# A change to a kernel

A Trainium2 kernel in Tile for eight cores. Each change is traced through the code before it is run; then its result is given, and at the end why.

## The inputs

From the reference program:

~~~python
kernel_name = 'mk_seq_postln_d2_jaxref_r8_f10104'
~~~

The reference program's inputs, by name, type and shape, before any split over the cores:

~~~text
L0_attn_hidden_states: bfloat16 [2, 1024, 256]
L0_attn_Wqkv_w: bfloat16 [4096, 256]
L0_attn_Wqkv_b: bfloat16 [4096]
L0_attn_lambda_q1: bfloat16 [128]
L0_attn_lambda_k1: bfloat16 [128]
L0_attn_lambda_q2: bfloat16 [128]
L0_attn_lambda_k2: bfloat16 [128]
L0_attn_subln_w: bfloat16 [256]
L0_attn_out_w: bfloat16 [256, 2048]
L0_attn_out_b: bfloat16 [256]
L0_ffn_W1: bfloat16 [1024, 256]
L0_ffn_W2: bfloat16 [256, 1024]
L0_ffn_W3: bfloat16 [1024, 256]
L1_attn_Wq: bfloat16 [256, 256]
L1_attn_bq: bfloat16 [256]
L1_attn_Wk: bfloat16 [256, 256]
L1_attn_bk: bfloat16 [256]
L1_attn_Wv: bfloat16 [256, 256]
L1_attn_bv: bfloat16 [256]
L1_attn_Wo: bfloat16 [256, 256]
L1_attn_bo: bfloat16 [256]
L1_ffn_w12: bfloat16 [8, 256, 256]
L1_ffn_w3: bfloat16 [8, 256, 128]
L1_ffn_router_w: bfloat16 [8, 256]
L1_ffn_expert_bias: bfloat16 [8]
L1_ffn_sw1: bfloat16 [1024, 256]
L1_ffn_sw2: bfloat16 [1024, 256]
L1_ffn_sw3: bfloat16 [256, 1024]
~~~

## The kernel

This version passes the check below. Parts that the changes do not touch are left out, as marked.

~~~python
import math
import numpy as np
import concourse.bass as bass
from concourse import mybir
from concourse.libnrt import (
    PhysicalAddress,
    get_dma_mask_from_physical,
    logical_to_physical_core_id,
)
BF = mybir.dt.bfloat16
HF = mybir.dt.float16
F32 = mybir.dt.float32
# ... lines 13 to 15 left out
POOL = mybir.EngineType.Pool
# ... lines 17 to 55 left out
def kernel(tc, ins, outs):
# ... lines 57 to 90 left out
        for ht in range(4):
# ... lines 92 to 106 left out
    with ExitStack() as es:
        wp = es.enter_context(tc.sbuf_pool(name="wp", bufs=1))
        sm = es.enter_context(tc.sbuf_pool(name="sm", bufs=3))
        wk = es.enter_context(tc.sbuf_pool(name="wk", bufs=2))
        l0_stack = ExitStack()
        l0 = l0_stack.enter_context(tc.sbuf_pool(name="l0", bufs=1))
        l0_psum = ExitStack()
        pS = es.enter_context(tc.psum_pool(name="pS", bufs=2))
        pO = l0_psum.enter_context(tc.psum_pool(name="pO", bufs=3))
        pX = l0_psum.enter_context(tc.psum_pool(name="pX", bufs=1))
        def S_tile():
            return pS.tile([128, 2, 512], F32, name="ps_s", tag="s")
        pool = {}
        def O_tile():
            return pool["o"].tile([128, 512], F32, name="ps_o", tag="o")
        pool["o"], pool["x"] = pO, pX
        T = nc.sync.dma_start_transpose
        wq = ins["L0_attn_Wqkv_w"]
        xT = [l0.tile([128, 2, 512], BF, name=f"xT{t}") for t in range(2)]
        wkT = l0.tile([128, 2, 256], BF, name="wkT")
        wqT = l0.tile([128, 2, 512], BF, name="wqT")
        wvT = l0.tile([128, 2, 256], BF, name="wvT")
        outwT = l0.tile([128, 4, 256], BF, name="outwT")
        w1T = wp.tile([128, 2, 1024], BF, name="w1T")
        w3T = wp.tile([128, 2, 1024], BF, name="w3T")
        w2T = l0.tile([128, 8, 256], BF, name="w2T")
        sw1T = wp.tile([128, 2, 1024], BF, name="sw1T")
        sw2T = wp.tile([128, 2, 1024], BF, name="sw2T")
        sw3T = wp.tile([128, 8, 256], BF, name="sw3T")
        w12T = wp.tile([128, 2, 2048], BF, name="w12T")
        we3T = wp.tile([128, 1, 2048], BF, name="we3T")
# ... lines 138 to 161 left out
        ident, m0, hadt = (ct[:, 128 * i : 128 * i + 128] for i in range(3))
# ... lines 163 to 174 left out
        cl = wp.tile([128, 384 + 1024 + 12], HF, name="cl")
        G(out=cl[:], in_=d_late[:, :])
        cd = wp.tile([128, 1376], HF, name="cd")
        G(cd[:], d_dyn[bass.ds(g_po * 128, 128), :])
        wqr = wp.tile([128, 2, 256], BF, name="wqr")
        wkr = wp.tile([128, 2, 256], BF, name="wkr")
        wvr = wp.tile([128, 2, 256], BF, name="wvr")
        wor = wp.tile([128, 2, 256], BF, name="wor")
        for f, t_, n in ((G, wqr, "Wq"), (G, wkr, "Wk"), (D, wvr, "Wv"), (D, wor, "Wo")):
            f(out=t_[:], in_=ins["L1_attn_" + n][:, :].rearrange("(a p) n -> p a n", p=128))
        bqk = wp.tile([128, 6], BF, name="bqk")
        for i, n in enumerate(("bq", "bk", "bv")):
            D(out=bqk[:, 2 * i : 2 * i + 2], in_=ins["L1_attn_" + n][:].rearrange("(a p) -> p a", p=128))
        bo = wp.tile([128, 256], BF, name="bo")
        D(out=bo[:], in_=ins["L1_attn_bo"][:].partition_broadcast(128))
        rwT = wp.tile([128, 2, 8], BF, name="rwT")
        for a in range(2):
# ... lines 192 to 201 stand in the diff
        nhalf = wp.tile([128, 1], F32, name="nhalf")
        nc.vector.memset(nhalf[:], -0.5)
        epst = wp.tile([128, 1], F32, name="epst")
# ... lines 205 to 207 left out
        def rsqrt_eps(var, eps, mul=1.0):
            v = sm.tile([128, 1], F32, name="rs_v")
            nc.vector.tensor_scalar(out=v[:], in0=var, scalar1=16.0 * mul, scalar2=16.0 * eps, op0=ALU.mult, op1=ALU.add)
            v4 = sm.tile([128, 1], F32, name="rs_v4")
            nc.vector.tensor_scalar(out=v4[:], in0=var, scalar1=4.0 * mul, scalar2=4.0 * eps, op0=ALU.mult, op1=ALU.add)
# ... lines 213 to 216 left out
            nc.vector.tensor_scalar(out=y[:].bitcast(I32), in0=y[:].bitcast(I32), scalar1=0x5F3759E0, scalar2=None, op0=ALU.add)
# ... lines 218 to 224 left out
        def layernorm(dst, ps, mul=1.0, on_pool=True):
            st = sm.tile([128, 6], F32, name="ln_st")
            nc.vector.bn_stats(out=st[:], in_=ps)
            mv = sm.tile([128, 2], F32, name="ln_mv")
            nc.vector.bn_aggr(out=mv[:], in_=st[:])
            eps = EPS / mul**2
            if on_pool:
                v = sm.tile([128, 1], F32, name="ln_v")
                nc.vector.tensor_scalar(out=v[:], in0=mv[:, 1:2], scalar1=eps, scalar2=None, op0=ALU.add)
                rs = sm.tile([128, 1], F32, name="ln_rs")
                nc.gpsimd.tensor_tensor(out=rs[:], in0=v[:], in1=nhalf[:], op=ALU.pow)
            else:
                rs = rsqrt_eps(mv[:, 1:2], eps)
            nc.vector.tensor_scalar(out=dst, in0=ps, scalar1=mv[:, 0:1], scalar2=rs[:], op0=ALU.subtract, op1=ALU.mult)
        def transposed(src, dst):
            tp = pool["x"].tile([128, 2, 128], HF, name="tp", tag="x")
# ... lines 241 to 260 stand in the diff
        qkvbf = wp.tile([128, 6], F32, name="qkvbf")
        nc.vector.tensor_copy(qkvbf[:], qkvb[:])
        qT = [l0.tile([128, 4, 512], BF, name=f"qT{t}") for t in range(2)]
        kT = [l0.tile([128, 2, 512], BF, name=f"kT{t}") for t in range(2)]
        va = [l0.tile([128, 4, 258], BF, name=f"va{t}") for t in range(2)]
        for t in range(2):
            nc.vector.memset(va[t][:, :, 256:258], 1.0)
        def evac(dst, src, bcol, on_act):
            if on_act:
                nc.scalar.activation(dst, src, AF.Identity, bias=qkvbf[:, bcol : bcol + 1])
            else:
                nc.vector.tensor_scalar(out=dst, in0=src, scalar1=qkvbf[:, bcol : bcol + 1], scalar2=None, op0=ALU.add)
        def proj_k(qb):
            ps = S_tile()
# ... lines 275 to 280 stand in the diff
            ps = S_tile()
            for m in range(2):
                h = 2 * hp + m
                for a in range(2):
                    nc.tensor.matmul(
                        ps[:, m, :],
                        lhsT=wqT[:, a, 128 * h : 128 * h + 128],
                        rhs=xT[qb][:, a, :].rearrange("p (i j c) -> p i c j", i=4, c=4),
# ... lines 289 to 303 stand in the diff
                    in1=vb[:].unsqueeze(1).broadcast_to([128, 2, 256]),
                    op=ALU.add,
# ... lines 306 to 313 stand in the diff
                ps = S_tile()
                for m in range(2):
                    nc.tensor.matmul(
                        ps[:, m, c0:512],
                        lhsT=kT[kt // 4][:, m, 128 * (kt % 4) : 128 * (kt % 4) + 128],
                        rhs=qT[qb][:, 2 * hp + m, c0:512],
                        start=True,
# ... lines 321 to 326 stand in the diff
                        in0=pt[:, :, c0 : c0 + 128],
                        in1=m0.unsqueeze(1).broadcast_to([128, 2, 128]),
                        op=ALU.mult,
                    )
# ... lines 331 to 338 stand in the diff
                om = O_tile()
                o.append(om)
                for kt in range(i + 1):
                    nc.tensor.matmul(
                        om[:, 0:257],
                        lhsT=pts[qb, hp, kt][:, m, col : col + 128],
                        rhs=va[kt // 4][:, kt % 4, 0:257],
                        start=kt == 0,
                        stop=kt == i,
                    )
                nc.vector.reciprocal(rlall[:, i, hp, m : m + 1], om[:, 256:257])
                if m == 1:
                    t2 = sm.tile([128, 256], F32, name="t2")
# ... lines 352 to 360 stand in the diff
            rr = sm.tile([128, 1], F32, name="rr")
            if i >= 4 and hp:
                rr = rsqrt_eps(ss[:], EPS, 1.0 / 256)
            else:
                lg = sm.tile([128, 1], F32, name="lg")
# ... lines 366 to 386 stand in the diff
        cur = bA
        steps = []
        for st, h in enumerate((1, 2, 4)):
            sv = (w2T, bA, bB)[st][:].rearrange("p (n two h) d -> p n two h d", two=2, h=h)
            dv = (bA, bB, bA)[st][:].rearrange("p (n two h) d -> p n two h d", two=2, h=h)
            for n in range(8 // (2 * h)):
                for j in range(h):
                    for o_, op in ((0, ALU.add), (1, ALU.subtract)):
                        steps.append((dv[:, n, o_, j], sv[:, n, 0, j], sv[:, n, 1, j], op))
        def butterfly(n):
            for o_, a_, b_, op in steps[:n]:
                nc.gpsimd.tensor_tensor(out=o_, in0=a_, in1=b_, op=op)
            del steps[:n]
        def fold_w2(a):
            ps = O_tile()
            nc.tensor.matmul(ps[:], lhsT=hadt, rhs=cur[:, 2 * a : 2 * a + 2, :], start=True, stop=True)
            nc.scalar.activation(w2h[:, 2 * a : 2 * a + 2, :], ps[:].rearrange("p (a b) -> p a b", a=2), AF.Copy, scale=1.0 / 64)
        def enter():
            for n_, t_ in enumerate((xT[0], xT[1], wkT, wqT, wvT, outwT, w1T, w3T, w2T, sw1T, sw2T, sw3T, w12T, we3T)):
                nc.gpsimd.tensor_copy(r1[0][0:1, 0, n_ : n_ + 1], t_[0:1, 0, 0:1])
            return es.enter_context(
                tc.collective(replica_groups=GROUPS, shared_outs=[r1[0][:], r1[1][:], G2[0][:], G2[1][:], ev[0][:], ev[1][:]], sems=6)
            )
        def group_send(make):
            for arm in tc.SwitchCoreId([POOL], n=128):
                me = arm.logical % 8
                b0 = me - me % 4
                tg = _rank_targets(arm, range(b0, b0 + 4), 4)
                for pieces in make(me % 4):
                    cc.remote_dma_fused([_transfer(pa, m, sem.sem, src(r % 4), dst) for r, pa, m in tg for sem, src, dst in [pieces]])
        def send_partial(i):
            def make(me):
                yield (
                    cc.sems[i // 4],
                    lambda r: snd[32 * r : 32 * r + 32, i, :],
                    r1[i // 4][32 * (i % 4) : 32 * (i % 4) + 32, me, :],
                )
            group_send(make)
        qkb = wp.tile([128, 2, 4], F32, name="qkb")
# ... lines 426 to 432 stand in the diff
                nc.vector.tensor_copy(qkb[:, :, par::2], ps[:].rearrange("p (n a) -> p n a", n=2))
                pw = O_tile()
                nc.tensor.matmul(pw[:], lhsT=cl[:, 128 + 128 * par : 256 + 128 * par], rhs=wor[:], start=True, stop=True)
                nc.vector.tensor_copy(wop[:, par::2, :], pw[:].rearrange("p (a n) -> p a n", a=2))
            nc.vector.tensor_scalar(out=qkb[:, 0, :], in0=qkb[:, 0, :], scalar1=0.25, scalar2=None, op0=ALU.mult)
            for ht in range(4):
                nc.gpsimd.tensor_scalar(out=qcb[:, ht, :], in0=cd[:, 256 * ht : 256 * ht + 256], scalar1=qkb[:, 0, ht : ht + 1], scalar2=None, op0=ALU.add)
            bvr = wp.tile([128, 2, 128], BF, name="bvr")
            nc.vector.tensor_copy(bvr[:], bqk[:, 4:6].unsqueeze(2).broadcast_to([128, 2, 128]))
            pb = pool["x"].tile([128, 256], F32, name="ps_bv", tag="x")
            for a in range(2):
                nc.tensor.matmul(pb[:], lhsT=bvr[:, a, :], rhs=wor[:, a, :], start=a == 0, stop=a == 1)
            nc.vector.tensor_tensor(out=bvob[:], in0=pb[:], in1=bo[:], op=ALU.add)
        wqp = wp.tile([128, 2, 16, 32], BF, name="wqp")
        wkp = wp.tile([128, 2, 16, 32], BF, name="wkp")
        xob = wp.tile([128, 2, 256], HF, name="xob")
        lself = wp.tile([128, 128], F32, name="lself")
        hmf = wp.tile([128, 12], F32, name="hmf")
        kc = cl[:, 384:1408]
        P_ = nc.gpsimd
        prep = []
        for t_, s_ in ((wqp, wqr), (wkp, wkr)):
            for a in range(2):
                prep.append((P_.memset, t_[:, a], 0.0))
                prep.append((P_.tensor_copy, t_[:, a, :, 0:16], s_[:, a, :].rearrange("p (h d) -> p h d", d=16)))
        prep.append((P_.tensor_copy, lself[:], cl[:, 0:128]))
# ... lines 459 to 464 stand in the diff
            del prep[:n]
        def lambdas():
            lp = wp.tile([128, 2], F32, name="lp")
            lv = lamt[:].rearrange("p (a b) -> p a b", b=2)
            nc.gpsimd.tensor_tensor(out=lp[:].unsqueeze(2), in0=lv[:, :, 0:1], in1=lv[:, :, 1:2], op=ALU.mult)
# ... lines 470 to 472 left out
            nc.scalar.activation(le[:], lps[:], AF.Exp)
            nc.gpsimd.tensor_scalar(out=nlam[:], in0=le[:, 0:1], scalar1=le[:, 1:2], scalar2=LAMBDA_INIT, op0=ALU.subtract, op1=ALU.add)
            subs = wp.tile([128, 2], F32, name="subs")
            nc.gpsimd.tensor_scalar(out=subs[:], in0=subw[:], scalar1=1.0 - LAMBDA_INIT, scalar2=None, op0=ALU.mult)
            for c in range(4):
                nc.gpsimd.tensor_scalar(out=owT[:, c, :], in0=outwT[:, c, :], scalar1=subs[:, c % 2 : c % 2 + 1], scalar2=None, op0=ALU.mult)
        last = {}
        x2b = [None, None]
        x2T = [None, None]
        def ffn_round(h_out, gw, uw, xin, cw=None):
            ps = S_tile()
            for n, w in ((0, gw), (1, uw)):
                for j in range(4):
                    for a in range(2):
# ... lines 487 to 526 stand in the diff
            def make(me):
# ... lines 528 to 647 stand in the diff
        pool["x"] = es.enter_context(tc.psum_pool(name="pX2", bufs=2, reuse_waits="tile"))
        l1 = es.enter_context(tc.sbuf_pool(name="l1", bufs=1, reuse_waits="tile"))
        q2m = [l1.tile([128, 4, 4, 128], HF, name=f"q2m{t}") for t in range(2)]
        k1 = [l1.tile([128, 4, 512], HF, name=f"k1{t}") for t in range(2)]
        def l1_q(t):
            ps = pool["x"].tile([128, 512], F32, name="ps_q", tag="x")
            for ht in range(4):
                for a in range(2):
# ... lines 656 to 661 stand in the diff
            )
            for hr in range(4):
                nc.vector.tensor_scalar(out=q2m[t][:, hr], in0=q2[:], scalar1=hmf[:, hr : hr + 1], scalar2=None, op0=ALU.mult)
        def l1_kv(t):
            G3 = l1.tile([128, 2, 512], HF, name="G3", bufs=2)
            for a in range(2):
                (nc.vector.tensor_copy if a else nc.gpsimd.tensor_copy)(
# ... lines 669 to 687 stand in the diff
                    nc.scalar.copy(dst, src)
        starts = (0, 128, 224, 288)
        mk1 = cd[:, 1024:1344]
        onT = [[l1.tile([128, 2, 128], HF, name=f"onT{t}{g}") for g in range(2)] for t in range(2)]
        rcall = [l1.tile([128, 4, 128], F32, name=f"rcall{t}") for t in range(2)]
        def masked(dst, n):
            m = mk1 if n == 1 else mk1.unsqueeze(1).broadcast_to([128, n, 320])
            nc.vector.tensor_tensor(out=dst, in0=dst, in1=m, op=ALU.mult)
        def l1_score(ps, t, kh, h, base):
            ht, hr = divmod(h, 4)
            for kk in range(4):
                lo = 32 * kk if kh == t else 0
                c0 = base + (starts[kk] if kh == t else 128 * kk)
                nc.tensor.matmul(
                    ps[:, c0 : c0 + 128 - lo], lhsT=k1[kh][:, ht, 128 * kk : 128 * kk + 128], rhs=q2m[t][:, hr, ht, lo:128], start=True, stop=kh != t or h >= STEEP
                )
                if kh == t and h < STEEP:
                    nc.tensor.matmul(ps[:, c0 : c0 + 32], lhsT=ident, rhs=cd[:, 1344:1376], start=False, stop=True)
        def l1_pv(ot, t, kh, h, pt, base, first, last):
            hr = h % 4
            for kk in range(4):
                lo = 32 * kk if kh == t else 0
                c0 = base + (starts[kk] if kh == t else 128 * kk)
                nc.tensor.matmul(
                    ot[:, lo:128],
                    lhsT=v_of(kh, kk, h),
                    rhs=pt[:, c0 : c0 + 128 - lo],
                    start=False,
                    stop=last and hr == 3 and kk == 3,
                    skip_group_check=True,
                )
# ... lines 719 to 754 stand in the diff
        def l1_out(t):
            ps = pool["x"].tile([128, 256], F32, name="ps_r", tag="x")
            nc.tensor.matmul(ps[:], lhsT=ident, rhs=x2b[t][:], start=True, stop=False)
# ... lines 758 to 769 stand in the diff
            se = sm.tile([128, 8], F32, name="se")
            nc.vector.tensor_tensor(out=se[:], in0=sc[:], in1=eb[:], op=ALU.add)
# ... lines 772 to 777 left out
            nc.vector.scalar_tensor_tensor(out=k0[:], in0=hmf[:, 4:12], scalar=mf[:, 0:1], in1=sc[:], op0=ALU.is_equal, op1=ALU.mult)
            k1_ = sm.tile([128, 8], F32, name="k1_")
            nc.vector.scalar_tensor_tensor(out=k1_[:], in0=hmf[:, 4:12], scalar=mf[:, 1:2], in1=sc[:], op0=ALU.is_equal, op1=ALU.mult)
            nc.vector.tensor_tensor(out=k0[:], in0=k0[:], in1=k1_[:], op=ALU.add)
            su = sm.tile([128, 1], F32, name="su")
            nc.vector.reduce_sum(su[:], k0[:], axis=AX.X)
# ... lines 784 to 792 stand in the diff
                x3T[t],
# ... lines 794 to 808 stand in the diff
                x3T[t],
                cws[:],
            )
        def ffn1_down(t):
            py = O_tile()
            nc.tensor.matmul(py[:, 0:256], lhsT=ident2[:], rhs=x3[t][:], start=True, stop=False)
            for j in range(16):
                rhs = sw3T[:, j, :] if j < 8 else we3T[:, 0, 256 * (j - 8) : 256 * (j - 8) + 256]
                nc.tensor.matmul(py[:, 0:256], lhsT=h1[t][:, j, :], rhs=rhs, start=False, stop=j == 15)
            fin = wp.tile([128, 256], BF, name=f"fin{t}")
            layernorm(fin[:], py[:, 0:256], mul=0.5)
            inc = cc.remote_dma_broadcast_einops(ev[t][:], fin[:], remote_sem=cc.sems[4 + t], repeat="R p d -> S p R d")
            cc.wait_inc(cc.sems[4 + t], inc, acquire=[ev[t][:]])
            for b in range(2):
# ... lines 823 to 857 stand in the diff
~~~

## The check

Each version is built for the chip and then run in the instruction-level simulator with its race detector on. The run must end, and the outputs must be finite and agree with the reference within bounds. A version can fail by a data race, a semaphore race, a deadlock, NaN or inf, wrong values, a read of memory that it has not written, or a refusal by the build. The simulator fills memory that was never written with NaN and refuses most reads of bytes that still belong to an earlier tile. Tile gives a tile its slot at its first write; tiles of one tag take their slots in the order in which the code first writes them, while other ready work may be reordered; a deadlock over slots is found when the kernel is built.

## Change 1, to the kernel above

~~~diff
--- before.py
+++ after.py
@@ -192,10 +192,18 @@
             D(out=rwT[:, a, :], in_=ins["L1_ffn_router_w"][:, 128 * a : 128 * a + 128].rearrange("e p -> p e"))
         eb = wp.tile([128, 8], BF, name="eb")
         D(out=eb[:], in_=ins["L1_ffn_expert_bias"][:].partition_broadcast(128))
+        vbase = (0, 672, 768, 128)
+        v1p = [wp.tile([128, 4, 1408], HF, name=f"v1p{t}") for t in range(2)]
+        def v_of(t, kk, h):
+            g, r = divmod(h, 4)
+            w0 = 160 * g + vbase[r] - 32 * r
+            return v1p[t][:, kk, w0 : w0 + 128]
         onesf = wp.tile([128, 128], F32, name="onesf")
         nc.vector.memset(onesf[:], 1.0)
         warm = wp.tile([128, 512], BF, name="warm")
         nc.vector.memset(warm[:], 0.0)
+        for kk in range(4):
+            nc.vector.memset(v1p[0][:, kk], 0.0)
         wps = S_tile()
         for _ in range(9):
             nc.tensor.matmul(wps[:, 0, :], lhsT=warm[:, 0:128], rhs=warm[:], start=True, stop=True)
@@ -241,20 +249,6 @@
             for e in range(2):
                 nc.tensor.transpose(tp[:, e, :], src[:, 128 * e : 128 * e + 128], ident)
             nc.scalar.copy(dst, tp[:])
-        vbase = (0, 672, 768, 128)
-        v1p = [wp.tile([128, 4, 1408], HF, name=f"v1p{t}") for t in range(2)]
-        def v_of(t, kk, h):
-            g, r = divmod(h, 4)
-            w0 = 160 * g + vbase[r] - 32 * r
-            return v1p[t][:, kk, w0 : w0 + 128]
-        for t in range(2):
-            for kk in range(4):
-                (nc.gpsimd if t else nc.vector).memset(v1p[t][:, kk], 0.0)
-            for b0 in vbase:
-                ones = v1p[t][:, :, b0 : b0 + 640].rearrange("p k (g w) -> p k g w", w=160)[:, :, :, 16:17]
-                (nc.gpsimd if t else nc.vector).memset(ones, 1.0)
-        ident2 = wp.tile([128, 128], HF, name="ident2")
-        nc.vector.tensor_scalar(out=ident2[:], in0=ident, scalar1=2.0, scalar2=None, op0=ALU.mult)
         r1 = [wp.tile([128, 4, 256], HF, name=f"r1{t}") for t in range(2)]
         G2 = [wp.tile([128, 4, 2, 128], HF, name=f"G2{t}") for t in range(2)]
         ev = [wp.tile([128, 8, 256], BF, name=f"ev{t}") for t in range(2)]
@@ -275,6 +269,7 @@
             for m in range(2):
                 for a in range(2):
                     nc.tensor.matmul(ps[:, m, :], lhsT=wkT[:, a, 128 * m : 128 * m + 128], rhs=xT[qb][:, a, :], start=a == 0, stop=a == 1)
+            yield
             for m in range(2):
                 evac(kT[qb][:, m, :], ps[:, m, :], 4 + m, False)
         def proj_q(qb, hp):
@@ -289,15 +284,17 @@
                         start=a == 0,
                         stop=a == 1,
                     )
+            yield
             for m in range(2):
                 evac(qT[qb][:, 2 * hp + m, :], ps[:, m, :], 2 * hp + m, m == 0)
-        def proj_v(qb, ihs):
-            for ih in ihs:
+        def proj_v(qb, ih):
+            if True:
                 ps = S_tile()
                 for m in range(2):
                     i = 2 * ih + m
                     for a in range(2):
                         nc.tensor.matmul(ps[:, m, 0:256], lhsT=xT[qb][:, a, 128 * i : 128 * i + 128], rhs=wvT[:, a, :], start=a == 0, stop=a == 1)
+                yield
                 nc.vector.tensor_tensor(
                     out=va[qb][:, 2 * ih : 2 * ih + 2, 0:256],
                     in0=ps[:, :, 0:256],
@@ -306,8 +303,8 @@
                 )
         scale = 128**-0.5
         pts = {}
-        def score(qb, hp, kts):
-            for kt in kts:
+        def score(qb, hp, kt):
+            if True:
                 c0 = max(0, 128 * kt - 512 * qb)
                 pt = l0.tile([128, 2, 512], BF, name="pt", bufs=14)
                 pts[qb, hp, kt] = pt
@@ -321,6 +318,7 @@
                         stop=True,
                     )
                 nc.scalar.activation(pt[:, :, c0:512], ps[:, :, c0:512], AF.Exp, scale=scale)
+                yield
                 if 128 * kt >= 512 * qb:
                     nc.vector.tensor_tensor(
                         out=pt[:, :, c0 : c0 + 128],
@@ -331,8 +329,7 @@
         nlam = wp.tile([128, 1], F32, name="nlam")
         rlall = wp.tile([128, 8, 2, 2], F32, name="rlall")
         oTs = {}
-        ods, obs = {}, {}
-        def pvA(i, hp):
+        def pv(i, hp):
             qb, col = i // 4, 128 * (i % 4)
             o = []
             for m in (1, 0):
@@ -352,9 +349,7 @@
                     nc.vector.tensor_scalar(out=t2[:], in0=om[:, 0:256], scalar1=rlall[:, i, hp, 1:2], scalar2=nlam[:], op0=ALU.mult, op1=ALU.mult)
             od = sm.tile([128, 256], F32, name="od")
             nc.vector.scalar_tensor_tensor(out=od[:], in0=o[1][:, 0:256], scalar=rlall[:, i, hp, 0:1], in1=t2[:], op0=ALU.mult, op1=ALU.subtract)
-            ods[i, hp] = od
-        def pvB(i, hp):
-            od = ods.pop((i, hp))
+            yield
             sq = sm.tile([128, 256], BF, name="sq")
             ss = sm.tile([128, 1], F32, name="ss")
             nc.scalar.activation(sq[:], od[:], AF.Square, accum_out=ss[:])
@@ -366,21 +361,23 @@
                 nc.scalar.activation(lg[:], ss[:], AF.Ln, scale=1.0 / 256, bias=epst[:])
                 nc.scalar.activation(rr[:], lg[:], AF.Exp, scale=-0.5)
             ob = sm.tile([128, 256], HF, name="ob")
+            yield
             nc.vector.tensor_scalar(out=ob[:], in0=od[:], scalar1=rr[:], scalar2=None, op0=ALU.mult)
-            obs[i, hp] = ob
-        def pvC(i, hp):
-            ob = obs.pop((i, hp))
+            yield
             if (i, 0) not in oTs:
                 oTs[i, 0] = l0.tile([128, 4, 128], HF, name="oTs", bufs=5)
             transposed(ob, oTs[i, 0][:, 2 * hp : 2 * hp + 2, :])
+            if hp:
+                yield
+                op = pool["x"].tile([128, 256], F32, name="op", tag="x")
+                for e in range(4):
+                    nc.tensor.matmul(op[:], lhsT=oTs[i, 0][:, e, :], rhs=owT[:, e, :], start=e == 0, stop=e == 3)
+                nc.vector.tensor_copy(snd[:, i, :], op[:])
+                if i >= 4:
+                    send_partial(i)
         snd = l0.tile([128, 8, 256], HF, name="snd")
         owT = l0.tile([128, 4, 256], HF, name="owT")
-        def outproj(i):
-            op = pool["x"].tile([128, 256], F32, name="op", tag="x")
-            for e in range(4):
-                nc.tensor.matmul(op[:], lhsT=oTs[i, 0][:, e, :], rhs=owT[:, e, :], start=e == 0, stop=e == 3)
-            nc.vector.tensor_copy(snd[:, i, :], op[:])
-        es.enter_context(tc.manual_schedule(engines={POOL, mybir.EngineType.PE, mybir.EngineType.Activation}))
+        es.enter_context(tc.manual_schedule(engines={POOL, mybir.EngineType.PE, mybir.EngineType.Activation, mybir.EngineType.DVE}))
         bA = l0.tile([128, 8, 256], HF, name="bA")
         bB = l0.tile([128, 8, 256], HF, name="bB")
         w2h = wp.tile([128, 8, 256], HF, name="w2h")
@@ -426,7 +423,9 @@
         qcb = wp.tile([128, 4, 256], F32, name="qcb")
         wop = wp.tile([128, 4, 256], HF, name="wop")
         bvob = wp.tile([128, 256], F32, name="bvob")
+        ident2 = wp.tile([128, 128], HF, name="ident2")
         def l1_constants():
+            nc.vector.tensor_scalar(out=ident2[:], in0=ident, scalar1=2.0, scalar2=None, op0=ALU.mult)
             for par in range(2):
                 ps = pool["x"].tile([128, 4], F32, name="ps_b", tag="x")
                 nc.tensor.matmul(ps[:], lhsT=cl[:, 128 + 128 * par : 256 + 128 * par], rhs=bqk[:, 0:4], start=True, stop=True)
@@ -459,6 +458,12 @@
         prep.append((P_.tensor_copy, hmf[:], cl[:, 1408:1420]))
         for t in range(2):
             prep.append((lambda o_, a_, b_: P_.tensor_tensor(out=o_, in0=a_, in1=b_, op=ALU.add), xob[:, t, :], xown[:, t, :], outb[:]))
+        for kk in range(4):
+            prep.append((P_.memset, v1p[1][:, kk], 0.0))
+        for t in range(2):
+            for b0 in vbase:
+                ones = v1p[t][:, :, b0 : b0 + 640].rearrange("p k (g w) -> p k g w", w=160)[:, :, :, 16:17]
+                prep.append((P_.memset, ones, 1.0))
         def l1_prep(n):
             for f, *args in prep[:n]:
                 f(*args)
@@ -487,40 +492,54 @@
                         nc.tensor.matmul(ps[:, n, 128 * j : 128 * j + 128], lhsT=w(j, a), rhs=xin[:, a, :], start=a == 0, stop=a == 1)
             th = wk.tile([128, 512], F32, name="th")
             nc.scalar.activation(th[:], ps[:, 0, :], AF.Tanh, scale=0.5)
+            yield
             sg = wk.tile([128, 512], HF, name="sg")
             nc.vector.scalar_tensor_tensor(out=sg[:], in0=th[:], scalar=1.0, in1=ps[:, 0, :], op0=ALU.add, op1=ALU.mult)
             if cw is not None:
                 nc.vector.tensor_tensor(out=sg[:], in0=sg[:], in1=cw, op=ALU.mult)
             nc.vector.tensor_tensor(out=h_out.rearrange("p j t -> p (j t)"), in0=ps[:, 1, :], in1=sg[:], op=ALU.mult)
         x1, x1T, hT, x2 = {}, {}, {}, {}
-        def ffn0_norm(t):
-            ps = pool["x"].tile([128, 256], F32, name="ps_r", tag="x")
-            nc.tensor.matmul(ps[:], lhsT=ident, rhs=xob[:, t, :], start=True, stop=False)
+        def ffn0(t):
+            ps = O_tile()[:, 0:256]
+            nc.tensor.matmul(ps, lhsT=ident, rhs=xob[:, t, :], start=True, stop=False)
             for s in range(4):
-                nc.tensor.matmul(ps[:], lhsT=ident, rhs=r1[t][:, s, :], start=False, stop=s == 3)
+                nc.tensor.matmul(ps, lhsT=ident, rhs=r1[t][:, s, :], start=False, stop=s == 3)
             x1[t] = wk.tile([128, 256], HF, name="x1")
-            layernorm(x1[t][:], ps[:], on_pool=t == 1)
-        def ffn0_turn(t):
+            layernorm(x1[t][:], ps, on_pool=False)
+            yield
+            yield
             x1T[t] = wk.tile([128, 2, 128], HF, name="x1T")
             transposed(x1[t], x1T[t][:])
             hT[t] = wk.tile([128, 8, 128], HF, name="hT")
-        def ffn0_round(t, k):
-            ffn_round(
-                hT[t][:, 4 * k : 4 * k + 4, :],
-                lambda j, a: w1T[:, a, 512 * k + 128 * j : 512 * k + 128 * j + 128],
-                lambda j, a: w3T[:, a, 512 * k + 128 * j : 512 * k + 128 * j + 128],
-                x1T[t],
-            )
-        def ffn0_down(t):
-            ps = pool["x"].tile([128, 256], F32, name="ps_r", tag="x")
-            nc.tensor.matmul(ps[:], lhsT=ident, rhs=x1[t][:], start=True, stop=False)
+            yield
+            rounds = [
+                ffn_round(
+                    hT[t][:, 4 * k : 4 * k + 4, :],
+                    lambda j, a, k=k: w1T[:, a, 512 * k + 128 * j : 512 * k + 128 * j + 128],
+                    lambda j, a, k=k: w3T[:, a, 512 * k + 128 * j : 512 * k + 128 * j + 128],
+                    x1T[t],
+                )
+                for k in range(2)
+            ]
+            next(rounds[0])
+            yield
+            next(rounds[1])
+            next(rounds[0], None)
+            yield
+            next(rounds[1], None)
+            yield
+            ps = O_tile()[:, 0:256]
+            nc.tensor.matmul(ps, lhsT=ident, rhs=x1[t][:], start=True, stop=False)
             for j in range(8):
-                nc.tensor.matmul(ps[:], lhsT=hT[t][:, j, :], rhs=w2h[:, j, :], start=False, stop=j == 7)
+                nc.tensor.matmul(ps, lhsT=hT[t][:, j, :], rhs=w2h[:, j, :], start=False, stop=j == 7)
             x2[t] = wk.tile([128, 256], HF, name="x2")
-            layernorm(x2[t][:], ps[:], on_pool=t == 1)
-        def ffn0_x2T(t):
+            layernorm(x2[t][:], ps, on_pool=False)
+            yield
+            yield
             x2T[t] = wp.tile([128, 2, 128], HF, name=f"x2T{t}")
             transposed(x2[t], x2T[t][:])
+            yield
+            share(t)
         def share(t):
             x2b[t] = wp.tile([128, 256], HF, name=f"x2b{t}")
             nc.gpsimd.tensor_tensor(out=x2b[t][:], in0=x2[t][:], in1=bvob[:], op=ALU.add)
@@ -528,120 +547,70 @@
                 yield (cc.sems[2 + t], lambda r: x2T[t][:], G2[t][:, me, :, :])
             group_send(make)
             cc.wait_inc(cc.sems[2 + t], 16, acquire=[G2[t][:]], expected_ns=3500)
-        proj_k(0)
-        proj_q(0, 0)
-        score(0, 0, [0])
-        proj_q(0, 1)
-        score(0, 0, [1])
-        proj_v(0, [0])
-        score(0, 0, [2])
-        proj_v(0, [1])
-        score(0, 0, [3])
-        score(0, 1, [0])
+        active = []
+        def tick(*new):
+            for g in [*active, *new]:
+                if next(g, g) is g:
+                    if g in active:
+                        active.remove(g)
+                elif g not in active:
+                    active.append(g)
+        def call(f, *args):
+            f(*args)
+            yield
+        def send_first():
+            for i in range(4):
+                send_partial(i)
+            cc.wait_inc(cc.sems[0], 64, acquire=[r1[0][:]])
+            butterfly(24)
+        tick(proj_k(0))
+        tick(proj_q(0, 0))
+        tick()
+        tick(score(0, 0, 0))
+        tick(proj_q(0, 1))
+        tick(score(0, 0, 1))
+        tick(proj_v(0, 0))
+        tick(score(0, 0, 2))
+        tick(proj_v(0, 1))
         lambdas()
-        pvA(0, 0)
-        score(0, 1, [1])
-        pvA(1, 0)
-        score(0, 1, [2])
-        pvB(0, 0)
-        pvA(2, 0)
-        score(0, 1, [3])
-        pvC(0, 0)
-        pvB(1, 0)
-        pvA(3, 0)
-        proj_k(1)
-        pvC(1, 0)
-        pvB(2, 0)
-        pvA(0, 1)
-        proj_q(1, 0)
-        pvC(2, 0)
-        pvB(3, 0)
-        pvA(1, 1)
-        score(1, 0, [0])
-        pvC(3, 0)
-        pvB(0, 1)
-        proj_v(1, [0])
-        pvA(2, 1)
-        score(1, 0, [1])
-        pvC(0, 1)
-        pvB(1, 1)
-        proj_v(1, [1])
-        pvA(3, 1)
-        score(1, 0, [2])
-        outproj(0)
-        pvC(1, 1)
-        pvB(2, 1)
-        score(1, 0, [3])
-        outproj(1)
-        pvC(2, 1)
-        pvB(3, 1)
-        score(1, 0, [4])
-        proj_q(1, 1)
-        outproj(2)
-        pvC(3, 1)
-        pvA(4, 0)
-        score(1, 0, [5])
-        outproj(3)
-        l1_prep(12)
+        l1_prep(99)
+        tick(score(0, 0, 3))
+        tick(score(0, 1, 0), pv(0, 0))
+        tick(score(0, 1, 1), pv(1, 0))
+        tick(score(0, 1, 2), pv(2, 0))
+        tick(score(0, 1, 3), pv(3, 0))
+        tick(proj_k(1), pv(0, 1))
+        tick(proj_q(1, 0), pv(1, 1))
+        tick(score(1, 0, 0), proj_v(1, 0))
+        tick(pv(2, 1), score(1, 0, 1))
+        tick(proj_v(1, 1), pv(3, 1))
+        tick(score(1, 0, 2), proj_q(1, 1))
+        tick(score(1, 0, 3))
+        tick(score(1, 0, 4))
+        tick(pv(4, 0), score(1, 0, 5))
         cc = enter()
-        for i in range(4):
-            send_partial(i)
-        cc.wait_inc(cc.sems[0], 64, acquire=[r1[0][:]])
-        butterfly(24)
-        score(1, 0, [6])
-        pvB(4, 0)
-        pvA(5, 0)
-        score(1, 0, [7])
-        score(1, 1, [0])
-        pvC(4, 0)
-        pvB(5, 0)
-        pvA(6, 0)
-        score(1, 1, [1])
-        score(1, 1, [2])
-        pvC(5, 0)
-        pvB(6, 0)
-        pvA(7, 0)
-        score(1, 1, [3])
-        score(1, 1, [4])
-        pvC(6, 0)
-        pvB(7, 0)
-        pvA(4, 1)
-        score(1, 1, [5])
-        pvC(7, 0)
-        pvA(5, 1)
-        score(1, 1, [6])
-        pvB(4, 1)
-        ffn0_norm(0)
-        score(1, 1, [7])
-        pvC(4, 1)
-        pvB(5, 1)
-        pvA(6, 1)
-        fold_w2(0)
-        fold_w2(1)
-        outproj(4)
-        send_partial(4)
-        pvC(5, 1)
-        pvB(6, 1)
-        ffn0_turn(0)
-        pvA(7, 1)
-        fold_w2(2)
-        fold_w2(3)
-        outproj(5)
-        send_partial(5)
-        pvC(6, 1)
-        pvB(7, 1)
-        ffn0_round(0, 0)
-        outproj(6)
-        send_partial(6)
-        pvC(7, 1)
-        ffn0_round(0, 1)
-        outproj(7)
-        send_partial(7)
+        send_first()
+        tick(pv(5, 0), score(1, 0, 6))
+        tick(score(1, 0, 7))
+        tick(pv(6, 0), score(1, 1, 0))
+        tick(score(1, 1, 1))
+        tick(pv(7, 0), score(1, 1, 2))
+        tick(score(1, 1, 3))
+        tick(score(1, 1, 4))
+        tick(pv(4, 1), score(1, 1, 5))
+        tick(score(1, 1, 6))
+        tick(pv(5, 1), score(1, 1, 7))
+        tick(ffn0(0))
+        tick(call(fold_w2, 0), call(fold_w2, 1))
+        tick(pv(6, 1))
+        tick(call(fold_w2, 2), call(fold_w2, 3))
+        tick(pv(7, 1))
+        tick(call(l1_constants))
+        for _ in range(4):
+            tick()
         cc.wait_inc(cc.sems[1], 64, acquire=[r1[1][:]])
-        ffn0_down(0)
-        l1_constants()
-        ffn0_x2T(0)
-        share(0)
+        while active:
+            tick()
         l0_psum.close()
         l0_stack.close()
         pool["o"] = es.enter_context(tc.psum_pool(name="pO2", bufs=2, reuse_waits="tile"))
@@ -656,6 +625,7 @@
                     nc.tensor.matmul(
                         ps[:, 128 * ht : 128 * ht + 128], lhsT=wqp[:, a, 4 * ht : 4 * ht + 4, :], rhs=x2T[t][:, a, :], start=a == 0, stop=a == 1
                     )
+            yield
             q2 = l1.tile([128, 4, 128], HF, name="q2", bufs=2)
             nc.vector.scalar_tensor_tensor(
                 out=q2[:], in0=ps[:].rearrange("p (h j) -> p h j", h=4), scalar=0.25, in1=qcb[:, :, 128 * t : 128 * t + 128], op0=ALU.mult, op1=ALU.add
@@ -669,19 +639,26 @@
                     G3[:, a, :].rearrange("p (k r j) -> p r k j", r=4, j=32),
                     G2[t][:, :, a, :].rearrange("p r (k j) -> p r k j", j=32),
                 )
-            for ht in range(4):
-                ps = S_tile()[:, 0, :]
-                for a in range(2):
-                    nc.tensor.matmul(ps[:, :], lhsT=wkp[:, a, 4 * ht : 4 * ht + 4, :], rhs=G3[:, a, :], start=a == 0, stop=a == 1)
-                nc.vector.scalar_tensor_tensor(
-                    out=k1[t][:, ht, :], in0=ps[:, :], scalar=qkb[:, 1, ht : ht + 1], in1=kc[:, 512 * t : 512 * t + 512], op0=ALU.add, op1=ALU.add
-                )
+            yield
+            for hh in range(2):
+                ps = S_tile()
+                for n in range(2):
+                    ht = 2 * hh + n
+                    for a in range(2):
+                        nc.tensor.matmul(ps[:, n, :], lhsT=wkp[:, a, 4 * ht : 4 * ht + 4, :], rhs=G3[:, a, :], start=a == 0, stop=a == 1)
+                yield
+                for n in range(2):
+                    ht = 2 * hh + n
+                    nc.vector.scalar_tensor_tensor(
+                        out=k1[t][:, ht, :], in0=ps[:, n, :], scalar=qkb[:, 1, ht : ht + 1], in1=kc[:, 512 * t : 512 * t + 512], op0=ALU.add, op1=ALU.add
+                    )
             for kp in range(2):
                 ps = S_tile()
                 for j in range(2):
                     kt = 2 * kp + j
                     for a in range(2):
                         nc.tensor.matmul(ps[:, j, 0:256], lhsT=G3[:, a, 128 * kt : 128 * kt + 128], rhs=wvr[:, a, :], start=a == 0, stop=a == 1)
+                yield
                 for r in range(4):
                     src = ps[:, :, 0:256].rearrange("p j (g r d) -> p j g r d", r=4, d=16)[:, :, :, r, :]
                     dst = v1p[t][:, 2 * kp : 2 * kp + 2, vbase[r] : vbase[r] + 640].rearrange("p j (g w) -> p j g w", w=160)[:, :, :, 0:16]
@@ -719,36 +696,32 @@
         def l1_norm(ot, t, g):
             osb = l1.tile([128, 256], F32, name="osb", bufs=2)
             nc.scalar.copy(osb[:], ot[:, 0:256])
+            yield
             pl = pool["x"].tile([128, 256], F32, name="ps_l", tag="x")
             nc.tensor.matmul(pl[:], lhsT=lself[:], rhs=osb[:], start=True, stop=True)
+            yield
             rc = rcall[t][:, 2 * g : 2 * g + 2, :].rearrange("p h j -> p (h j)")
             nc.vector.reciprocal(rc, pl[:])
             nc.vector.tensor_tensor(out=onT[t][g][:].rearrange("p h j -> p (h j)"), in0=osb[:], in1=rc, op=ALU.mult)
-        def attend(t, kh, ots, first, last, pairs=range(8)):
+        def attend(t, kh, ots, first, last, hh):
             w = 320 if kh == t else 512
-            def weigh(hh, pt):
-                g, ht = hh // 4, hh // 2
-                for n in range(2):
-                    l1_pv(ots[g][:, 128 * (ht % 2) : 128 * (ht % 2) + 128], t, kh, 2 * hh + n, pt[:, n, :], 0, first, last)
-                if last and hh % 4 == 3:
-                    l1_norm(ots[g], t, g)
-            prev = None
-            for hh in pairs:
-                g, ht = hh // 4, hh // 2
-                if first and hh % 4 == 0:
-                    ots.append(O_tile())
-                    nc.tensor.matmul(ots[g][:, 0:256], lhsT=warm[:, 0:128], rhs=warm[:, 0:256], start=True, stop=False, skip_group_check=True)
-                ps = S_tile()
-                for n in range(2):
-                    l1_score(ps[:, n, :], t, kh, 2 * hh + n, 0)
-                pt = l1.tile([128, 2, 512], BF, name="p1", bufs=4)
-                nc.scalar.activation(pt[:, :, 0:w], ps[:, :, 0:w], AF.Exp)
-                if kh == t:
-                    masked(pt[:, :, 0:320], 2)
-                if prev:
-                    weigh(*prev)
-                prev = (hh, pt)
-            weigh(*prev)
+            g, ht = hh // 4, hh // 2
+            if first and hh % 4 == 0:
+                ots.append(O_tile())
+                nc.tensor.matmul(ots[g][:, 0:256], lhsT=warm[:, 0:128], rhs=warm[:, 0:256], start=True, stop=False, skip_group_check=True)
+            ps = S_tile()
+            for n in range(2):
+                l1_score(ps[:, n, :], t, kh, 2 * hh + n, 0)
+            pt = l1.tile([128, 2, 512], BF, name="p1", bufs=4)
+            nc.scalar.activation(pt[:, :, 0:w], ps[:, :, 0:w], AF.Exp)
+            yield
+            if kh == t:
+                masked(pt[:, :, 0:320], 2)
+            yield
+            for n in range(2):
+                l1_pv(ots[g][:, 128 * (ht % 2) : 128 * (ht % 2) + 128], t, kh, 2 * hh + n, pt[:, n, :], 0, first, last)
+            if last and hh % 4 == 3:
+                yield from l1_norm(ots[g], t, g)
         x3 = [l1.tile([128, 256], HF, name=f"x3{t}") for t in range(2)]
         x3T = [l1.tile([128, 2, 128], HF, name=f"x3T{t}") for t in range(2)]
         cb = [l1.tile([128, 8], HF, name=f"cb{t}") for t in range(2)]
@@ -758,12 +731,14 @@
             for ht in range(4):
                 nc.tensor.matmul(ps[:], lhsT=onT[t][ht // 2][:, ht % 2, :], rhs=wop[:, ht, :], start=False, stop=ht == 3)
             layernorm(x3[t][:], ps[:])
-        def l1_turn(t):
+            yield
+            yield
             transposed(x3[t], x3T[t][:])
-        def router(t):
+            yield
             pl = pool["x"].tile([128, 8], F32, name="ps_rt", tag="x")
             for a in range(2):
                 nc.tensor.matmul(pl[:], lhsT=x3T[t][:, a, :], rhs=rwT[:, a, :], start=a == 0, stop=a == 1)
+            yield
             sc = sm.tile([128, 8], F32, name="sc")
             nc.scalar.activation(sc[:], pl[:], AF.Tanh, scale=0.5)
             nc.vector.tensor_scalar(out=sc[:], in0=sc[:], scalar1=0.5, scalar2=0.5, op0=ALU.mult, op1=ALU.add)
@@ -784,9 +759,11 @@
             nc.vector.tensor_scalar(out=su[:], in0=su[:], scalar1=1e-9, scalar2=None, op0=ALU.add)
             nc.vector.reciprocal(su[:], su[:])
             nc.vector.tensor_scalar(out=cb[t][:], in0=k0[:], scalar1=su[:], scalar2=None, op0=ALU.mult)
+            cbb[t] = l1.tile([128, 8, 128], HF, name="cbb", bufs=2)
+            nc.gpsimd.tensor_copy(cbb[t][:], cb[t][:].unsqueeze(2).broadcast_to([128, 8, 128]))
         h1 = [l1.tile([128, 16, 128], HF, name=f"h1{t}") for t in range(2)]
         def ffn1_shared(t, k):
-            ffn_round(
+            yield from ffn_round(
                 h1[t][:, 4 * k : 4 * k + 4, :],
                 lambda j, a: sw1T[:, a, 512 * k + 128 * j : 512 * k + 128 * j + 128],
                 lambda j, a: sw2T[:, a, 512 * k + 128 * j : 512 * k + 128 * j + 128],
@@ -794,15 +771,12 @@
             )
         cbb = {}
         def ffn1_routed(t, k):
-            if k == 0:
-                cbb[t] = l1.tile([128, 8, 128], HF, name="cbb", bufs=2)
-                nc.gpsimd.tensor_copy(cbb[t][:], cb[t][:].unsqueeze(2).broadcast_to([128, 8, 128]))
             cps = O_tile()
             for j in range(4):
                 nc.tensor.matmul(cps[:, 128 * j : 128 * j + 128], lhsT=cbb[t][:, 4 * k + j, :], rhs=ident, start=True, stop=True)
             cws = l1.tile([128, 512], HF, name="cws", bufs=2)
             nc.scalar.copy(cws[:], cps[:])
-            ffn_round(
+            yield from ffn_round(
                 h1[t][:, 8 + 4 * k : 12 + 4 * k, :],
                 lambda j, a: w12T[:, a, 1024 * k + 256 * j : 1024 * k + 256 * j + 128],
                 lambda j, a: w12T[:, a, 1024 * k + 256 * j + 128 : 1024 * k + 256 * j + 256],
@@ -823,35 +797,43 @@
                 ovw = out[b, 512 * t : 512 * t + 512, :].rearrange("(j c) d -> j (c d)", c=4)
                 nc.sync.dma_start(out=ovw, in_=ev[t][:, 4 * b : 4 * b + 4, :].rearrange("j c d -> j (c d)"))
         ot0, ot1 = [], []
-        ffn0_norm(1)
-        l1_q(0)
-        ffn0_turn(1)
-        l1_kv(0)
-        ffn0_round(1, 0)
-        ffn0_round(1, 1)
-        attend(0, 0, ot0, True, True, range(0, 4))
-        ffn0_down(1)
-        attend(0, 0, ot0, True, True, range(4, 8))
-        ffn0_x2T(1)
-        share(1)
-        l1_q(1)
-        attend(1, 0, ot1, True, False, range(0, 4))
-        l1_out(0)
-        attend(1, 0, ot1, True, False, range(4, 8))
-        l1_turn(0)
-        l1_kv(1)
-        router(0)
-        attend(1, 1, ot1, False, True)
-        ffn1_shared(0, 0)
-        l1_out(1)
-        ffn1_shared(0, 1)
-        ffn1_routed(0, 0)
-        l1_turn(1)
-        router(1)
-        ffn1_routed(0, 1)
-        ffn1_shared(1, 0)
-        ffn1_down(0)
-        ffn1_shared(1, 1)
-        ffn1_routed(1, 0)
-        ffn1_routed(1, 1)
-        ffn1_down(1)
+        tick(l1_q(0))
+        tick(l1_kv(0))
+        for _ in range(4):
+            tick()
+        tick(ffn0(1))
+        for hh in range(8):
+            tick(attend(0, 0, ot0, True, True, hh))
+        while active:
+            tick()
+        tick(l1_q(1), l1_out(0))
+        tick()
+        for hh in range(8):
+            tick(attend(1, 0, ot1, True, False, hh))
+        tick(l1_kv(1))
+        while active:
+            tick()
+        for hh in range(8):
+            tick(attend(1, 1, ot1, False, True, hh))
+        tick(ffn1_shared(0, 0))
+        tick()
+        tick(ffn1_shared(0, 1))
+        tick()
+        tick(l1_out(1))
+        tick(ffn1_routed(0, 0))
+        tick()
+        tick(ffn1_routed(0, 1))
+        tick()
+        tick()
+        tick(call(ffn1_down, 0))
+        tick(ffn1_shared(1, 0))
+        tick(ffn1_shared(1, 1))
+        while active:
+            tick()
+        tick(ffn1_routed(1, 0))
+        tick(ffn1_routed(1, 1))
+        while active:
+            tick()
+        tick(call(ffn1_down, 1))
+        while active:
+            tick()
~~~

### Trace

1. The diff, hunk by hunk.
 - `vbase`, `v1p` and `v_of` move up; `v1p[0]` is zeroed on DVE. `v1p[1]` zeros and both sets of ones move into `prep` on Pool; `ident2` moves into `l1_constants`.
 - `proj_k/q/v`, `score`, `ffn_round`, `l1_q`, `l1_kv`, `l1_norm`, `attend`, `l1_out` and the routed and shared FFN become generators. `pvA/B/C` and `outproj` merge into `pv`.
 - `manual_schedule` gains DVE.
 - The `ffn0_*` helpers become `ffn0`, whose two accumulators move from `pool["x"]` to `O_tile()`.
 - `l1_kv` keeps two `ht` per S tile; `attend` handles one `hh` per generator.
 - The router joins `l1_out`, which now fills `cbb`. `tick` replaces the flat call list.

2. `tick` runs `for g in [*active, *new]`: older generators advance first, in insertion order, then new ones. Program order per manual engine therefore follows that list exactly.

3. Moved initialisers. Is `v1p` zeroed and given ones before its first read? `memset(v1p[0][:, kk], 0.0)` stands near `warm`, and `l1_prep(99)` issues the `v1p[1]` zeros, then all ones, before the layer-1 section. `ident2` is written by `tick(call(l1_constants))`, ahead of `ffn1_down`. The memsets in `l1_prep` are SBUF writes on Pool, which is legal. Tile orders the DVE and Pool writes. Closed.

4. Early ticks, S tag (2 slots of 2 banks). With T1 = `proj_k(0)`, its tile is read by `evac` at T2, before `proj_q(0, 0)` takes the next slot. At T17 `score(1, 0, 0)` and `proj_v(1, 0)` are new: `proj_q(1, 0)` evacuates first, then two tiles are taken. The score tile is read by Exp before its yield. Closed.

5. Data order of the `pv` generators. `pv(0, 0)` at T11 follows `score(0, 0, 0)` at T4 and its mask at T5. `pv(4, 0)` at T23 needs `score(1, 0, 4)` of T22, whose mask runs first in T23 because it is already active. `pv(7, 1)` at T38 needs `score(1, 1, 7)` of T33. Each `od` (3 slots) lives through three phases, and the oldest finishes before the newest is written. `pt` with 14 slots: `score(1, 0, 6)` is the 15th and reuses the first, last read by `pv(3, 0)` at T14. Closed.

6. Sends. `send_first` follows T23, and `pv(3, 1)`, started at T19, writes `snd[:, 3, :]` in its fifth phase, at T23. `pv(7, 1)` reaches `send_partial(7)` at T42, before `wait_inc(cc.sems[1], 64)` after T43. Four sends of 16 match 64 in both halves. `share(0)` at T43 reads `bvob`, written at T39. Closed.

7. PSUM of the first half: S 4 banks, O 3, x 1, eight in all. The O tiles of `pv`, `ffn0(0)` and `fold_w2` are fully read before the yield that follows their writing. x tiles are copied out at once. Closed.

8. Second half: `pool["o"]` becomes `pO2` with `bufs=2`, so only two O tiles can be live. Which generators hold one across ticks? `attend` does: `if first and hh % 4 == 0: ots.append(O_tile())` followed by the `warm` matmul, the first write. The tile is freed only after `nc.scalar.copy(osb[:], ot[:, 0:256])` in `l1_norm`, in the third phase of `hh` 3 or 7.

9. Count from U1 = `tick(ffn0(1))`.
 - U1: `ffn0` writes its first O tile and layernorm reads it; that tile is free again.
 - U2: `ffn0` reaches its second yield; `attend` hh 0 writes `ot0[0]`.
 - U3: `ffn0` transposes; hh 1 is new.
 - U4: `next(rounds[0])`; hh 2.
 - U5: `next(rounds[1])`, then round 0 ends; hh 3, first phase.
 - U6: round 1 ends; hh 3, second phase (mask); hh 4 is new and writes `ot0[1]`.
 - U7: `ffn0` resumes at `ps = O_tile()[:, 0:256]` and issues `nc.tensor.matmul(ps, lhsT=ident, rhs=x1[t][:], ...)`.

10. Could a slot be free at U7? `ot0[1]` was first written at U6 and has most of its heads ahead. `ot0[0]` still lacks the `l1_pv` matmuls of hh 3, which run in that generator's third phase, also U7. `ffn0(1)` entered `active` at U1 and hh 3 at U5, so the `ffn0` matmul precedes hh 3's `l1_pv` on PE. The Activation copy that would free `ot0[0]` needs those `l1_pv` results.

11. The circle: the PE `ffn0` down matmul needs an O slot; the slot needs the copy of `ot0[0]`; the copy needs hh 3's `l1_pv`; that work stands behind the down matmul on PE. PE is in `manual_schedule(engines={POOL, mybir.EngineType.PE, ...})`, so the later matmuls are not pulled forward. Could another engine free a slot? Only `ot0[0]` and `ot0[1]` occupy the pool, and both need later PE work. The former code drew this accumulator from `pool["x"]`, which has its own slots. The suspicion does not close.

12. S tag around the same ticks: at U5 `rounds[1]` takes a tile while `rounds[0]` still has one to be read. The pending reads of round 0 are DVE work that needs no later PE instruction, and hh 2's tile is read by Exp at U4. Even if PE must wait for round 0's slot, DVE frees it. No second circle there.

13. Remaining places, briefly. `cbb` is filled at the end of `l1_out`, before `ffn1_routed` reads it. `rs` inside layernorm moves from Pool to DVE with the `rsqrt_eps` used elsewhere.

14. Weighing: data order and semaphore counts hold in the first half, but three live tiles are demanded of the two-slot O tag at U7, with PE order fixed. This follows from the schedule for every core and every input. The forecast is a slot deadlock found when the kernel is built, before any value can be wrong.

Verdict before the run: it deadlocks (chance of passing: 4 in 100).

### Result

The version deadlocked.

~~~text
concourse.bass_interp.DeadlockException: Deadlock detected!
Tile ps_o_2683 (needed by I-2684, InstMatmult from kernel.py::532) is waiting for a slot of tag 'o' of pool 'pO2' (bufs=2); all of that tag's slots are held by ps_o_2534, ps_o_2670.
If the tiles on a line above must be live at the same time, raise bufs= for their tag or give some of them another tag.
Core 0, ins I-2685, InstMatmult from kernel.py::534 deadlocked waiting for instruction I-2684, InstMatmult from kernel.py::532 to start in instruction I-2685
Core 0, ins I-2686, InstMatmult from kernel.py::534 deadlocked waiting for instruction I-2685, InstMatmult from kernel.py::534 to start in instruction I-2686
Core 0, ins I-2687, InstMatmult from kernel.py::534 deadlocked waiting for instruction I-2686, InstMatmult from kernel.py::534 to start in instruction I-2687
Core 0, ins I-2695, InstBNStats from kernel.py::235 deadlocked waiting for instruction I-2692, InstMatmult from kernel.py::534 to complete in instruction I-2695
Core 0, ins I-2697, InstBNStatsAggregate from kernel.py::237 deadlocked waiting for instruction I-2695, InstBNStats from /opt
~~~

## Trying a fix

Steps 9 to 11 found it: `ps_o_2683` is the down accumulator of `ffn0(1)`, I-2684 its first matmul, and `ps_o_2534` and `ps_o_2670` are `ot0[0]` and `ot0[1]` in `pO2`. A repair must take this accumulator off tag `o`, since PSUM's eight banks are full.

~~~diff
--- before.py
+++ after.py
@@ -529,5 +529,5 @@
             next(rounds[1], None)
             yield
-            ps = O_tile()[:, 0:256]
+            ps = pool["x"].tile([128, 256], F32, name="ps_r", tag="x")[:, 0:256]
             nc.tensor.matmul(ps, lhsT=ident, rhs=x1[t][:], start=True, stop=False)
             for j in range(8):
~~~

At U7 no x tile is live, and `layernorm` reads the new one before the yield, so no later PE work is needed. In the first half the single x slot is likewise never held across a yield. Afterwards x peaks at two of two, at U9 and beside `l1_q(1)`. Later O tiles come once `ot1` is copied out. Banks stay at eight. The risk left is a race or wrong value that the deadlock hid. Chance of passing: 82 in 100.

The patched version passed the check.

The run confirms that with the down accumulator on tag `x` the build completes and the outputs agree; the patched version was not run on a chip. The patch cures the fault. It gives up part of the change: this accumulator leaves tag `o` in the first half too, where `pX` has one slot. "A repair must take this accumulator off tag `o`" is too strong: starting `hh` 4 after `ot0[0]` is copied would also leave a slot.

## Why change 1 failed

The rule, stated under "The check", is that a tile gets its slot at its first write, so a first write needs a slot whose tile's last use neither stands behind that write on an engine with fixed order nor needs work that does. Before the change `ffn0_down` used `pool["x"]`, and `attend` over `range(0, 4)` had already weighed its four pairs and copied out its tile.

On a chip. The build stops while the instructions are being ordered, so no program exists and nothing reaches a chip.

The trace in hindsight. The forecast was right. Steps 9 to 11 decided it, and a recount agrees with them. Step 13 is false in "`rs` inside layernorm moves from Pool to DVE": only the two `ffn0(1)` calls move, since `on_pool=t == 1` already gave False for t = 0, and `l1_out` still uses Pool. It has no bearing on the outcome. Step 6's 16 per send rests partly on left-out `_transfer` lines. No second fault showed: the patched version passed the whole check.

To carry over. When flat calls become interleaved generators or an accumulator changes pool, count per tick which tiles of each affected tag are still live in every generator. Then check that the instruction that frees a slot does not need work issued later on the same fixed-order engine.
